# A change to a kernel

A Trainium2 kernel in raw Bass for eight cores. Each change is traced through the code before it is run; then its result is given, and at the end why.

## The inputs

The reference program's inputs, by name, type and shape, before any split over the cores:

~~~text
L0_attn_x: float32 [8, 512, 128]
L0_attn_Wq: float32 [128, 1024]
L0_attn_Wk: float32 [128, 1024]
L0_attn_Wv: float32 [128, 1024]
L0_attn_Wo: float32 [1024, 128]
L0_attn_rel_emb: float32 [32, 16]
L0_ffn_gate_w: float32 [2, 128]
L0_ffn_w1: float32 [2, 128, 512]
L0_ffn_b1: float32 [2, 512]
L0_ffn_w2: float32 [2, 512, 128]
L0_ffn_b2: float32 [2, 128]
L0_ffn_sw1: float32 [128, 512]
L0_ffn_sb1: float32 [512]
L0_ffn_sw2: float32 [512, 128]
L0_ffn_sb2: float32 [128]
L0_c: float32 [8, 128]
L0_wmod: float32 [128, 768]
~~~

## The kernel

This version passes the check below. Parts that the changes do not touch are left out, as marked.

~~~python
from contextlib import ExitStack
import numpy as np
import concourse.bass as bass
from concourse import mybir
F32 = mybir.dt.float32
F16 = mybir.dt.float16
BF16 = mybir.dt.bfloat16
ALU = mybir.AluOpType
ACT = mybir.ActivationFunctionType
AXX = mybir.AxisListType.X
CORES = 8
P = 128
S, D = 512, 128
H, DK = 16, 64
TPB = S // P
PAIRS = H // 2
# ... lines 17 to 22 left out
FAR = 91
BAND = 2 * FAR + P - 2
# ... lines 25 to 27 left out
K_HI, Q_HI, K_LO, Q_LO = range(4)
# ... lines 29 to 40 left out
WQ, WK, WV, WO = 0, P, 2 * P, 3 * P
W1 = PAIRS * PAIR_COLS
W2 = W1 + EXPERTS * HID
WCOLS = W2 + EXPERTS * HC * D
# ... lines 45 to 64 stand in the diff
    first = P * kt - FAR + 1
    q0, q1 = max(0, first), min(S, first + BAND)
    return q0, q1, q0 - first
# ... lines 68 to 94 left out
def adaln_program(nc, ins, consts, out):
# ... lines 96 to 100 left out
    with ctx:
# ... lines 102 to 104 left out
        def sem(name):
            return ctx.enter_context(nc.semaphore(name))
        twin = [ctx.enter_context(nc.psum_tensor(f"twin{i}", [P, 2 * S], F32)) for i in range(4)]
        bank = [twin[i // 2][:, i % 2 * S:i % 2 * S + S] for i in range(8)]
# ... lines 109 to 114 left out
        wqk_hi = sb("wqk_hi", [P, PAIRS * 2 * P], F16)
        w2_hi = sb("w2_hi", [P, WCOLS - W2], F16)
        w_lo = sb("w_lo", [P, WCOLS], F16)
        exp_bias = sb("exp_bias", [P, 1 + H * BAND])
# ... lines 119 to 124 left out
        probs = sb("probs", [P, 2 * TPB * S])
# ... lines 126 to 153 left out
        gate_diag = sb("gate_diag", [P, P])
# ... lines 155 to 159 left out
        ones = sb("ones", [P, P])
# ... lines 161 to 169 left out
        hid, hid_lo, xm = probs[:, 0:4 * S], probs_lo[:, 0:4 * S], probs_lo[:, 4 * S:8 * S]
        moe_T = sb("moe_T", [P, S])
        (tables_in, buckets_in, x_in, wmod_in, wmod_rest_in, indicator_in, keyrows_in, max_keys_in, bias_out, far_out,
         far_in, stored) = map(sem, ("tables_in", "buckets_in", "x_in", "wmod_in", "wmod_rest_in", "indicator_in",
                                     "keyrows_in", "max_keys_in", "bias_out", "far_out", "far_in", "stored"))
        spread_a = [sem("spread_a0"), sem("spread_a1")]
        spread_b = [sem("spread_b0"), sem("spread_b1")]
        first_spread = sem("first_spread")
        bias_in = [sem(f"bias_in{k}") for k in range(PAIRS)]
        w_in = [sem(f"w_in{k}") for k in range(PAIRS)]
        first_vo_in = sem("first_vo_in")
        ffn_in = [sem("ffn_in0"), sem("ffn_in1")]
        mrow_in = sem("mrow_in")
        first_topT_done, first_mrow_done, first_mrow_in = map(sem, ("first_topT_done", "first_mrow_done", "first_mrow_in"))
        exp_loaded, silu, mod_mm, mod_out, mod_ready = map(
            sem, ("exp_loaded", "silu", "mod_mm", "mod_out", "mod_ready"))
        rel_step, rel_turned, rel_mm, far_mm, bias_row = map(sem, ("rel_step", "rel_turned", "rel_mm", "far_mm", "bias_row"))
        far_step = sem("far_step")
        gates_ready, ffn_ready, gate_diff, gate_cast = sem("gates_ready"), sem("ffn_ready"), sem("gate_diff"), sem("gate_cast")
# ... lines 189 to 195 stand in the diff
              for ph in range(2)]
        (proj_done, scores_done, tops_done, top_done, topT_done, mrow_done, qkv_hi, qkv_lo, exp_done, band_done,
         lo_dve, lo_pool, pv_done, recip_done, norm_done, ctxT_done, ctx_out, wo_done) = map(
            sem, ("proj_done", "scores_done", "tops_done", "top_done", "topT_done", "mrow_done", "qkv_hi",
                  "qkv_lo", "exp_done", "band_done", "lo_dve", "lo_pool", "pv_done", "recip_done",
                  "norm_done", "ctxT_done", "ctx_out", "wo_done"))
        diag_done, spread_gate, wo_ready = sem("diag_done"), sem("spread_gate"), sem("wo_ready")
        ctx_right, attn_out, resid, x_kept = sem("ctx_right"), sem("attn_out"), sem("resid"), sem("x_kept")
        (gate_done, masked, up_done, hid_done, hid_lo_done, down_done, moe_done, moe_back, y_done) = map(
            sem, ("gate_done", "masked", "up_done", "hid_done", "hid_lo_done", "down_done", "moe_done", "moe_back",
                  "y_done"))
        block = ctx.enter_context(nc.Block())
        def st_bank(kt):
# ... lines 209 to 215 stand in the diff
            return s_twin(n, t)[:, hh * S:hh * S + S]
        def pv_bank(n, hh):
            return PROJ if n >= PAIRS - 2 and hh == 0 else PV
        CTX_BANKS = (TURN, PROJ)
        RESID_BANKS = (bank[3], bank[2])
        GATE_BANK, MOE_BANK = WOUT, PV
        UP_BANKS = (bank[0], bank[1], TURN)
        MOE_BACK = (PROJ, TURN)
        LN_BANKS = ((bank[0], bank[1]), (PROJ, TURN))
        LEFT, RIGHT = HALVES = slice(0, S // 2), slice(S // 2, S)
        LAST = PAIRS - 1
# ... lines 227 to 235 left out
        PROJECTIONS = FIRST_PROJECTIONS + [(n, k) for n in range(PAIRS) for k in range(3)
                                           if (n, k) not in FIRST_PROJECTIONS]
        COPIES = dict(zip(POOL_PARTS, (xn,)))
        def nth(n, k):
            return PROJECTIONS.index((n, k)) + 1
        def lo_part_done(n, k):
            for some, semaphore in ((ACT_PARTS, qkv_lo_act), (POOL_PARTS, qkv_lo_pool)):
                if (n, k) in some:
                    return semaphore, some.index((n, k)) + 1
            return qkv_lo, sum(p not in ACT_PARTS + POOL_PARTS for p in PROJECTIONS[:nth(n, k)])
        def projection_read(n, k):
            semaphore, count = lo_part_done(n, k)
            return (proj_copied if (n, k) in POOL_PARTS else semaphore), count
# ... lines 249 to 268 left out
        def biases_in(queue, n):
# ... lines 270 to 272 left out
            queue.dma_start(exp_bias[:, cols].rearrange("p (h c) -> p h c", h=2), toeplitz).then_inc(bias_in[n], 16)
# ... lines 274 to 276 left out
        def _(sp):
# ... lines 278 to 303 left out
            def spread_a_hi(n, h, signal):
                o, first = cols_a(n, h), part(n, K_HI).start
                sp.dma_start(op_a[0:DK, o:o + 2 * S], parts[h * DK:h * DK + DK, first:first + 2 * S]).then_inc(signal, 16)
            def spread_a_lo(n, h, signal):
                o, first = cols_a(n, h), part(n, K_HI).start
# ... lines 309 to 311 left out
            def spread_b_parts(n, h, signal):
                o, first = cols_b(n, h), part(n, Q_HI).start
                sp.dma_start(op_b[0:DK, o:o + 2 * S], parts[h * DK:h * DK + DK, first:first + 2 * S]).then_inc(signal, 16)
            def spread(n):
# ... lines 316 to 318 left out
                sp.wait_ge(*lo_part_done(n, 0))
                for h in range(2):
                    spread_a_lo(n, h, spread_a[n % 2])
                sp.wait_ge(*lo_part_done(n, 1))
# ... lines 323 to 332 left out
            sp.wait_ge(*lo_part_done(0, 0))
# ... lines 334 to 337 left out
            sp.wait_ge(*lo_part_done(0, 1))
# ... lines 339 to 361 left out
            for half in range(2):
                tiles = slice(half * TPB // 2, (half + 1) * TPB // 2)
                sp.wait_ge(y_done, half + 1)
                sp.dma_start(out_d[:, tiles, :], x[:, HALVES[half]].rearrange("p (t d) -> p t d", d=D)).then_inc(stored, 16)
            sp.wait_ge(stored, 32)
        @block.gpsimd
        def _(pool):
            def inverse_std(ph):
                pool.wait_ge(halves, 1)
                for half in range(2):
                    tiles = slice(2 * half, 2 * half + 2)
                    pool.wait_ge(ln[ph]["eps"], half + 1)
                    pool.tensor_tensor(rstd[:, tiles], var_eps[:, tiles], minus_half[:, tiles],
                                       ALU.pow).then_inc(ln[ph]["rstd"], 1)
            def pair_weights_lo(n, first=0, end=PAIR_COLS):
                if first == 0:
                    pool.wait_ge(wqk_hi_done, n + 1)
                    o = n * PAIR_COLS
                    mm = pool.tensor_tensor(w_lo[:, o:o + WV], w_raw[:, o:o + WV], qk_hi(n, 0, 2), ALU.subtract)
                if end > WV:
                    pool.wait_ge(*pair_loaded(n, WV))
                    o = n * PAIR_COLS + WV
                    mm = pool.tensor_tensor(w_lo[:, o:o + P], w_raw[:, o:o + P], w_top(o), ALU.subtract)
                mm.then_inc(w_lo_pool, 1)
            def far_constants():
                both, lo, rows = far[:, 0:2], far[:, 2:4], far[:, 4:6]
# ... lines 388 to 390 left out
                pool.tensor_tensor(lo, both, far_hi[:, :], ALU.subtract).then_inc(far_step, 1)
                pool.tensor_scalar(rows, far_hi[:, :], part_hi, None, ALU.mult)
                pool.wait_ge(far_step, 4)
                pool.tensor_scalar(both, lo, part_lo, None, ALU.mult).then_inc(far_step, 1)
                pool.wait_ge(far_step, 5)
                pool.tensor_tensor(rows, both, rows, ALU.add).then_inc(far_step, 1)
            def lo_part(n, k):
                pool.wait_ge(proj_copied, POOL_PARTS.index((n, k)) + 1)
# ... lines 399 to 409 left out
            pool.memset(ones[:, :], 1.0)
            inverse_std(0)
            pair_weights_lo(0, 0, WV)
            pool.wait_ge(tables_in, 16)
            far_constants()
            pair_weights_lo(0, WV)
# ... lines 416 to 433 stand in the diff
                                       ALU.subtract).then_inc(lo_pool, 1)
            def ffn_weights_lo(k):
                block = FFN_ORDER[k]
                o = W1 + block * PAIR_COLS
                cols = slice(o, o + PAIR_COLS)
                if o < W2:
                    pool.wait_ge(ffn_in[0], 16)
                    top = w_top(o, PAIR_COLS)
                else:
                    pool.wait_ge(ffn_hi_done, k // 2 + 1)
                    top = w2_hi[:, o - W2:o - W2 + PAIR_COLS]
                pool.tensor_tensor(w_lo[:, cols], w_raw[:, cols], top, ALU.subtract).then_inc(ffn_lo_done, 1)
# ... lines 446 to 450 left out
            def expert_constants():
                pool.wait_ge(gate_cast, 2)
                pool.tensor_tensor(gate_lo[:, :], gate32[:, :], gate_hi[:, :], ALU.subtract)
                pool.wait_ge(gates_ready, 1)
                pool.tensor_scalar(b2g[:, :], gates[:, 1:2], b2_sum[:, 1:2], None, ALU.mult).then_inc(ffn_ready, 1)
# ... lines 456 to 469 stand in the diff
                ffn_weights_lo(k)
        @block.scalar
        def _(act):
# ... lines 473 to 475 left out
            act.activation(cT[:, 2:3], minus_half[:, 0:1], ACT.Exp).then_inc(exp_loaded, 1)
            act.wait_ge(tables_in, 16)
            act.activation(cT[:, 1:2], tables[:, T_C:T_C + 1], ACT.Exp, scale=-1.0).then_inc(silu, 1)
# ... lines 479 to 483 left out
            def ffn_weights_hi(k):
                o = (FFN_ORDER[2 * k + 1] - FFN_BLOCKS // 2) * PAIR_COLS
# ... lines 486 to 488 left out
            def modulate_hi(ph, shift, scale):
                s = ln[ph]
                for half, psum in enumerate(LN_BANKS[ph]):
# ... lines 492 to 499 left out
            def exponentials(n, hh, kts):
                for kt in kts:
                    if kt == 0 and n > 0:
                        act.wait_ge(pv_done, 2 * n - 1 + hh)
                        act.wait_ge(lo_dve, lo_count(dve_lo_tiles, n - 1, hh))
# ... lines 505 to 511 stand in the diff
            def v_hi_part(n):
                act.wait_ge(proj_done, nth(n, 2))
                o = (n % RING) * 2 * TPB * VP
                act.activation(v_hi[:, o:o + 2 * TPB * VP].rearrange("p (a c) -> p a c", c=VP)[:, :, 0:DK],
                               proj_bank(n, 2)[:, :].rearrange("p (a c) -> p a c", c=DK), ACT.Copy).then_inc(qkv_hi, 1)
            def lo_part(n, k):
                act.wait_ge(rest_done, ACT_PARTS.index((n, k)) + 1)
# ... lines 519 to 526 left out
            def max_rows_out(n):
# ... lines 528 to 530 left out
                act.activation(max_row[:, :], TURN[0:2 * TPB, 0:P], ACT.Copy, scale=-1.0 / M_SCALE).then_inc(mrow_done, 1)
            def context_out(n):
                act.wait_ge(ctxT_done, n + 1)
                act.activation(ctxT[:, :], TURN[:, :], ACT.Copy).then_inc(ctx_out, 1)
# ... lines 535 to 537 left out
            act.activation(eb_row[:, :], WOUT[0:H, 0:OFFS], ACT.Exp).then_inc(bias_row, 1)
# ... lines 539 to 549 left out
            exponentials(0, 0, (0, 1))
            pair_hi_part(2, 0)
            exponentials(0, 0, (2,))
            pair_hi_part(2, 1)
            exponentials(0, 0, (3,))
            qk_weights_hi(3)
            act.wait_ge(ones_in_v, 1)
            v_hi_part(0)
            exponentials(0, 1, (0,))
            max_rows_out(1)
            exponentials(0, 1, (1,))
            v_hi_part(1)
            exponentials(0, 1, (2, 3))
            v_hi_part(2)
            for it in range(1, PAIRS):
                project = it + 2 < PAIRS
                exponentials(it, 0, (0, 1))
                if project:
                    pair_hi_part(it + 2, 0)
                if it + 3 < PAIRS:
                    qk_weights_hi(it + 3)
                if it == LAST:
# ... lines 572 to 596 stand in the diff
            act.wait_ge(ffn_ready, 1)
            for c in range(CHUNKS):
                e = (2, 0, 1)[c // HC]
# ... lines 600 to 614 left out
        def _(dve):
# ... lines 616 to 642 left out
            def normalise_rows(ph, tiles=range(TPB)):
                for t in tiles:
                    dve.wait_ge(ln[ph]["rstd"], t // 2 + 1)
                    dve.tensor_scalar(xn[:, t * P:t * P + P], row_tile(ph, t), mean_var[:, 2 * t:2 * t + 1],
                                      rstd[:, t:t + 1], ALU.subtract, ALU.mult).then_inc(ln[ph]["xn"], 1)
            def half_order(ph):
                return (1, 0) if ph == 0 else (0, 1)
            def modulated_rows(ph, shift, scale):
                for half in half_order(ph):
# ... lines 652 to 656 left out
                    dve.tensor_scalar(h32[:, cols], psum[:, cols], mod[:, scale:scale + 1], mod[:, shift:shift + 1],
                                      ALU.mult, ALU.add).then_inc(ln[ph]["h32"], 1)
            def modulated_lo(ph):
                for i, half in enumerate(half_order(ph)):
                    dve.wait_ge(ln[ph]["hi"], 2)
                    dve.wait_ge(ln[ph]["h32"], i + 1)
                    dve.tensor_tensor(hT_lo[:, HALVES[half]], h32[:, HALVES[half]], hT_hi[:, HALVES[half]],
                                      ALU.subtract).then_inc(ln[ph]["lo"], 1)
            def gates_from_mod():
                raw, size, sign = mod[:, 2:6:3], gates[:, 2:4], gates[:, 4:6]
                dve.wait_ge(mod_out, 1)
                dve.tensor_scalar(size, raw, -1.0, None, ALU.mult)
                dve.tensor_scalar(sign, raw, 0.0, 2.0, ALU.is_ge, ALU.mult)
                dve.tensor_scalar(mod[:, 4:5], mod[:, 4:5], 1.0, None, ALU.add)
                dve.drain()
                dve.tensor_tensor(size, size, raw, ALU.max)
                dve.tensor_scalar(sign, sign, -1.0, None, ALU.add)
                dve.drain()
                dve.tensor_scalar(size, size, 0.25, None, ALU.max)
                dve.drain()
                dve.tensor_tensor(gates[:, 0:2], size, sign, ALU.mult).then_inc(gates_ready, 1)
# ... lines 678 to 689 left out
            dve.tensor_tensor(cT[:, 1:2], tables[:, T_C:T_C + 1], cT[:, 2:3], ALU.mult).then_inc(silu, 1)
# ... lines 691 to 702 left out
            dve.tensor_tensor(far_of[:, :].rearrange("p (g h) -> p g h", g=2),
                              TURN[:, 0:H].rearrange("p (g h) -> p g h", g=2),
                              head_is.unsqueeze(1).to_broadcast([P, 2, HALF]), ALU.mult).then_inc(far_step, 1)
# ... lines 706 to 710 left out
            for g in range(2):
                dve.tensor_scalar(far_stage[:, g * S:g * S + S], indicator[:, :], far[:, 4 + g:5 + g], None,
                                  ALU.mult).then_inc(far_step, 1)
            def first_tops(hh):
                for t in range(TPB):
                    c = hh * TPB + t
                    dve.wait_ge(tops_done, c + 1)
                    dve.reduce_max(row_max[:, c:c + 1], FIRST_BANKS[t][:, :], AXX).then_inc(top_done, 1)
            def tops(n, t):
                if t == 0:
                    dve.wait_ge(topT_done, n)
                dve.wait_ge(tops_done, 8 * n + 2 * t + 2)
# ... lines 723 to 739 stand in the diff
                dve.wait_ge(qkv_hi, nth(n, k))
                dve.tensor_tensor(parts[:, part(n, LO_PART[k])], proj_bank(n, k)[:, :], parts[:, part(n, HI_PART[k])],
                                  ALU.subtract).then_inc(qkv_lo, 1)
            def v_lo_part(n):
                dve.wait_ge(qkv_hi, nth(n, 2))
                o, ol = (n % RING) * 2 * TPB * VP, (n % RING) * 2 * TPB * DK
                dve.tensor_tensor(v_lo[:, ol:ol + 2 * TPB * DK].rearrange("p (a c) -> p a c", c=DK),
                                  proj_bank(n, 2)[:, :].rearrange("p (a c) -> p a c", c=DK),
                                  v_hi[:, o:o + 2 * TPB * VP].rearrange("p (a c) -> p a c", c=VP)[:, :, 0:DK],
                                  ALU.subtract).then_inc(qkv_lo, 1)
            def gate_out_weights():
                for n in (LAST - 1, LAST):
                    dve.wait_ge(*pair_loaded(n, WO))
                dve.wait_ge(spread_gate, 1)
                weights = w_raw[:, (LAST - 1) * PAIR_COLS:(LAST + 1) * PAIR_COLS].rearrange("p (n c) -> p n c", n=2)
                dve.tensor_tensor(wo_gated[:, :].rearrange("p (n c) -> p n c", n=2), weights[:, :, WO:WO + P],
                                  TURN[:, 0:P].unsqueeze(1).to_broadcast([P, 2, P]), ALU.mult).then_inc(wo_ready, 1)
            def pv_tiles(n, hh):
                return pv_bank(n, hh)[:, 0:TPB * (DK + 1)].rearrange("p (t c) -> p t c", c=DK + 1)
            def reciprocals(n, hh):
                dve.wait_ge(pv_done, 2 * n + hh + 1)
                if 2 * n + hh > 0:
                    dve.wait_ge(norm_done, 2 * n + hh)
                dve.reciprocal(recip[:, :].unsqueeze(2), pv_tiles(n, hh)[:, :, DK:DK + 1]).then_inc(recip_done, 1)
            def normalise(n, hh, tiles=slice(0, TPB)):
                dve.wait_ge(recip_done, 2 * n + hh + 1)
                if hh == 0 and n > 0:
                    dve.wait_ge(ctxT_done, n)
                count = tiles.stop - tiles.start
                dve.tensor_tensor(ctx_n[:, :].rearrange("p (t c) -> p t c", c=P)[:, tiles, hh * DK:hh * DK + DK],
                                  pv_tiles(n, hh)[:, tiles, 0:DK],
                                  recip[:, tiles].unsqueeze(2).to_broadcast([P, count, DK]),
                                  ALU.mult).then_inc(norm_done, 1)
            first_tops(0)
            first_tops(1)
# ... lines 775 to 829 stand in the diff
            normalise(LAST, 1, slice(0, TPB // 2))
            normalise(LAST, 1, slice(TPB // 2, TPB))
            dve.wait_ge(ctxT_done, LAST + 2)
# ... lines 833 to 837 left out
            def mask(e, k):
# ... lines 839 to 841 left out
                dve.scalar_tensor_tensor(xm[:, o:o + S], GATE_BANK[:, :], 0.0, src[:, :],
                                         ALU.is_gt if e == 1 else ALU.is_le, ALU.mult).then_inc(masked, 1)
# ... lines 844 to 855 left out
            for half, source in enumerate(MOE_BACK):
# ... lines 857 to 861 left out
        def _(pe):
            def keep_warm(o, count):
                for _ in range(count):
# ... lines 865 to 868 left out
            def turn_rows(ph, half):
                for t in range(half * TPB // 2, (half + 1) * TPB // 2):
                    pe.wait_ge(ln[ph]["xn"], t + 1)
                    mm = pe.transpose(LN_BANKS[ph][half][:, t * P:t * P + P], xn[:, t * P:t * P + P], ident)
                mm.then_inc(ln[ph]["xT"], 1)
# ... lines 874 to 886 left out
            pe.matmul(TURN[:, 0:H], select, rel[:, :], start=True, stop=True).then_inc(far_mm, 1)
# ... lines 888 to 891 left out
            def wait_bank(n, k):
                before = [p for p in PROJECTIONS if nth(*p) < nth(n, k) and proj_bank(*p) is proj_bank(n, k)]
                if before:
                    pe.wait_ge(*projection_read(*before[-1]))
# ... lines 896 to 901 left out
            def v_passes(n, start):
                c = w_cols(n, WV)
                pe.wait_ge(*pair_split(n, WV))
                for t in range(TPB):
# ... lines 906 to 909 left out
                    mm = pe.matmul(o, hT_lo[:, rows], w_top(c.start), start=False, stop=t == TPB - 1)
                return mm
            def project(n, k):
                wait_bank(n, k)
                (v_passes(n, True) if k == 2 else q_or_k_passes(n, k, True)).then_inc(proj_done, 1)
            def project_hi(n, k):
                wait_bank(n, k)
                pe.wait_ge(wqk_hi_done, n + 1)
                mm = pe.matmul(proj_bank(n, k)[:, :], qk_hi(n, k), hT_hi[:, :], start=True, stop=True)
                mm.then_inc(proj_done, 1)
            def project_rest(n, k):
                pe.wait_ge(qkv_hi, nth(n, k))
                if k == 2:
# ... lines 923 to 926 left out
                    mm = v_passes(n, False)
                else:
                    pe.matmul(proj_bank(n, k)[:, :], minus_ident[:, :], parts[:, part(n, HI_PART[k])],
                              start=True, stop=False)
                    mm = q_or_k_passes(n, k, False)
                mm.then_inc(rest_done, 1)
            def first_rough_scores(hh, t):
                if hh == 1:
                    pe.wait_ge(top_done, TPB if t == 2 else t + 1)
                elif t == 0:
                    pe.wait_ge(qkv_hi, 2)
                elif t == 3:
                    pe.wait_ge(ln[0]["h32"], 2)
                head, q = slice(hh * DK, hh * DK + DK), part(0, Q_HI).start + t * P
                pe.matmul(FIRST_BANKS[t][:, :], parts[head, q:q + P], parts[head, part(0, K_HI)],
                          start=True, stop=True).then_inc(tops_done, 1)
# ... lines 943 to 949 stand in the diff
                if t == 0:
                    pe.wait_ge(qkv_hi, nth(n, 1))
                q = part(n, Q_HI).start + t * P
                for hh in range(2):
                    head = slice(hh * DK, hh * DK + DK)
                    pe.matmul(s_bank(n, t, hh)[:, :], parts[head, q:q + P], parts[head, part(n, K_HI)],
                              start=True, stop=True).then_inc(tops_done, 1)
            def scores(n, hh, kt):
# ... lines 958 to 963 stand in the diff
                    pe.wait_ge(*spread_a_done(n))
                if (n, hh, kt) == (0, 0, 1):
                    pe.wait_ge(mod_out, 1)
                a, b = cols_a(n, hh), cols_b(n, hh)
                keys, queries = op_a[:, a + kt * P:a + kt * P + P], op_a[:, a + S:a + 2 * S]
                pe.matmul(st_bank(kt)[:, :], keys, queries, start=True, stop=False)
                if kt == 0 and hh == 0:
                    if n == 0:
                        pe.wait_ge(first_mrow_in, 16)
                    else:
                        pe.wait_ge(*spread_b_done(n))
                        pe.wait_ge(mrow_in, 32 * n + 16)
                if (n, hh, kt) == (0, 1, 0):
                    pe.wait_ge(*spread_b_done(0))
                    pe.wait_ge(mrow_in, 16)
                keys, queries = op_b[0:B_ROWS, b + S + kt * P:b + S + kt * P + P], op_b[0:B_ROWS, b:b + S]
                pe.matmul(st_bank(kt)[:, :], keys, queries, start=False, stop=True).then_inc(scores_done, 1)
            def turn_tops(n):
                pe.wait_ge(top_done, 8 * n + 8)
                if n >= 3:
                    pe.wait_ge(ctx_out, n - 2)
# ... lines 985 to 1004 stand in the diff
                        vh, vl = v_hi[:, a * VP:a * VP + DK + 1], v_lo[:, a * DK:a * DK + DK]
                        pcol = (hh * TPB + kt) * S + t * P
                        p_hi = probs[:, pcol:pcol + P].bitcast(BF16)[:, 1:2 * P:2]
                        pe.matmul(pv_bank(n, hh)[:, o:o + DK + 1], p_hi, vh, start=kt == 0, stop=False)
# ... lines 1009 to 1015 stand in the diff
            def attend_last():
                n, hh = LAST, 1
                for kt in range(TPB):
                    for tiles, done in ((dve_lo_tiles(n, hh), lo_dve), (pool_lo_tiles(n, hh), lo_pool)):
                        if kt in tiles:
                            before = lo_count(dve_lo_tiles if done is lo_dve else pool_lo_tiles, n, 0)
                            pe.wait_ge(done, before + tiles.index(kt) + 1)
                    a = ((n % RING) * TPB + kt) * 2 + hh
                    vh, vl = v_hi[:, a * VP:a * VP + DK + 1], v_lo[:, a * DK:a * DK + DK]
                    for t in range(TPB):
                        o, pcol = t * (DK + 1), (hh * TPB + kt) * S + t * P
                        p_hi = probs[:, pcol:pcol + P].bitcast(BF16)[:, 1:2 * P:2]
                        pe.matmul(pv_bank(n, hh)[:, o:o + DK + 1], p_hi, vh, start=kt == 0 and t == 0, stop=False)
                        pe.matmul(pv_bank(n, hh)[:, o:o + DK], p_hi, vl, start=False, stop=False)
                        mm = pe.matmul(pv_bank(n, hh)[:, o:o + DK + 1], probs_lo[:, pcol:pcol + P], vh, start=False,
                                       stop=kt == TPB - 1 and t == TPB - 1)
                mm.then_inc(pv_done, 1)
# ... lines 1033 to 1040 stand in the diff
                    pe.wait_ge(ctx_out, n)
                for t in range(TPB):
                    mm = pe.transpose(TURN[:, t * P:t * P + P], ctx_n[:, t * P:t * P + P], ident)
                mm.then_inc(ctxT_done, 1)
            def out_product(n):
                o = n * PAIR_COLS + WO
                pe.wait_ge(ctx_out, n + 1)
                pe.matmul(WOUT[:, :], w_raw[:, o:o + P], ctxT[:, :], start=n == 0, stop=n == LAST - 2).then_inc(wo_done, 1)
            def token_product(n, half):
                for t in range(half * TPB // 2, (half + 1) * TPB // 2):
                    cols = slice(t * P, t * P + P)
                    mm = pe.matmul(RESID_BANKS[half][:, cols], ctxT[:, cols],
                                   wo_gated[:, (n - LAST + 1) * P:(n - LAST + 2) * P],
                                   start=False, stop=n == LAST and t % (TPB // 2) == 1)
                return mm
# ... lines 1056 to 1059 left out
            keep_warm(TURN, WARM_HEAD[4])
            for t in range(TPB):
                first_rough_scores(0, t)
            pe.wait_ge(ln[0]["lo"], 2)
# ... lines 1064 to 1067 left out
            pe.wait_ge(top_done, TPB)
# ... lines 1069 to 1072 left out
            project(1, 0)
            project(1, 1)
            pe.wait_ge(wmod_rest_in, 16)
            pe.wait_ge(top_done, 2 * TPB)
            for i in range(2, 6):
                mm = modulation(i)
            mm.then_inc(mod_mm, 1)
            pe.wait_ge(first_mrow_done, 1)
            turn_tops(0)
            rough_scores(1, 0)
            pe.wait_ge(bias_row, 1)
            rough_scores(1, 1)
# ... lines 1085 to 1088 left out
            scores(0, 0, 0)
            scores(0, 0, 1)
            rough_scores(1, 2)
            project(2, 0)
            scores(0, 0, 2)
            rough_scores(1, 3)
            project(2, 1)
            scores(0, 0, 3)
            project(0, 2)
            rough_scores(2, 0)
            scores(0, 1, 0)
            turn_tops(1)
            scores(0, 1, 1)
            project(1, 2)
            scores(0, 1, 2)
            rough_scores(2, 1)
# ... lines 1105 to 1152 stand in the diff
            pe.wait_ge(ctx_out, LAST)
            for half in range(2):
                token_product(LAST - 1, half)
            for half in range(2):
                pe.wait_ge(norm_done, 2 * LAST + 2 + half)
                for t in range(half * TPB // 2, (half + 1) * TPB // 2):
                    mm = pe.transpose(CTX_BANKS[half][:, t * P:t * P + P], ctx_n[:, t * P:t * P + P], ident)
                mm.then_inc(ctxT_done, 1)
            for half, (signal, count) in enumerate(((ctx_out, PAIRS), (ctx_right, 1))):
# ... lines 1162 to 1166 left out
                token_product(LAST, half).then_inc(resid, 1)
# ... lines 1168 to 1171 left out
            def up(c, passes=("hi", "lo")):
# ... lines 1173 to 1188 left out
                if "lo" in passes:
# ... lines 1190 to 1209 left out
            pe.wait_ge(ln[1]["lo"], 2)
# ... lines 1211 to 1218 left out
            for t in range(TPB):
# ... lines 1220 to 1222 left out
                mm = pe.transpose(o[:, t * P:t * P + P], moe_T[:, t * P:t * P + P], ident)
                if t % 2 == 1:
                    mm.then_inc(moe_back, 1)
# ... lines 1226 to 1260 left out
~~~

## The check

Each version is built for the chip and then run in the instruction-level simulator with its race detector on. The run must end, and the outputs must be finite and agree with the reference within bounds. A version can fail by a data race, a semaphore race, a deadlock, NaN or inf, wrong values, a read of memory that it has not written, or a refusal by the build. The simulator fills memory that was never written with NaN and refuses most reads of bytes that still belong to an earlier tile. The race detector takes semaphore waits and drains, with what follows from them, as order. Queue order serves between TensorE's matmuls and transposes, except in the row-tile case below; on another engine it does not order a compute instruction's write after an earlier compute instruction's read, whatever the distance. It also counts as data races, when nothing orders them, two engines on one PSUM bank and 32-partition quadrant, reads included; two matmuls from different row tiles of one tiling mode into one bank and quadrant; and two Pool instructions in which different Q7 cores both read or both write the same 16 partitions, the cores being counted from each operand's start partition. A wait on an engine's compute instruction covers its earlier compute instructions. Most reads of SBUF or PSUM bytes last written under another tensor's name are refused, padding included.

## Change 1, to the kernel above

~~~diff
--- before.py
+++ after.py
@@ -45,20 +45,15 @@
 FFN_BLOCKS = (WCOLS - W1) // PAIR_COLS
 WARM = (8, 3)
 WARM_HEAD = (11, 3, 2, 2, 4, 3)
-POOL_LO = ((2, 3), (2, 3))
-POOL_LO_BUT_LAST, POOL_LO_LAST = ((), ()), ((), (1,))
+POOL_LO = ((0, 1, 2, 3), (0, 1, 2, 3))
+POOL_LO_BUT_LAST, POOL_LO_LAST = ((0, 2), (0, 2)), ((0, 2), (0, 2))
 ACT_PARTS = ((0, 0), (0, 1))
 POOL_PARTS = ((1, 1),)
-DVE_BAND_LAST = (2, 3)
 FFN_ORDER = (2, 5, 0, 3, 1, 4)
 def pool_lo_tiles(n, hh):
     return {PAIRS - 2: POOL_LO_BUT_LAST, PAIRS - 1: POOL_LO_LAST}.get(n, POOL_LO)[hh]
 def dve_lo_tiles(n, hh):
     return [kt for kt in range(TPB) if kt not in pool_lo_tiles(n, hh)]
-def dve_bands(n, hh):
-    return DVE_BAND_LAST if (n, hh) == (PAIRS - 1, 1) else ()
-def pool_bands(n, hh):
-    return [kt for kt in range(TPB) if kt not in dve_bands(n, hh)]
 def lo_count(tiles, n, hh):
     return sum(len(tiles(i, j)) for i in range(n + 1) for j in range(2) if (i, j) <= (n, hh))
 def band_of(kt):
@@ -189,7 +184,7 @@
         wqk_hi_done, w_lo_pool = sem("wqk_hi_done"), sem("w_lo_pool")
         minus_filled, rest_done, qkv_lo_act = sem("minus_filled"), sem("rest_done"), sem("qkv_lo_act")
         proj_copied, qkv_lo_pool = sem("proj_copied"), sem("qkv_lo_pool")
-        band_dve = sem("band_dve")
+        exp_band = sem("exp_band")
         ffn_hi_done, ffn_lo_done = sem("ffn_hi_done"), sem("ffn_lo_done")
         ones_in_v, halves, idle_filled = sem("ones_in_v"), sem("halves"), sem("idle_filled")
         ln = [{k: sem(f"ln{ph}_{k}") for k in ("stats", "aggr", "eps", "rstd", "xn", "xT", "h32", "hi", "lo")}
@@ -209,7 +204,7 @@
             return bank[kt % 2]
         PV, PROJ, TURN, WOUT = bank[4], bank[5], bank[6], bank[7]
         FIRST_BANKS = (bank[2], bank[3], TURN, bank[1])
-        IDLE_ROUGH = ((1, 1), (1, 3), (2, 1), (2, 3), (3, 1))
+        IDLE_ROUGH = ((1, 1), (1, 3), (2, 1), (2, 3))
         def s_twin(n, t):
             return twin[3 if (n, t) in IDLE_ROUGH else 1]
         def s_bank(n, t, hh):
@@ -416,18 +411,10 @@
             pair_weights_lo(1)
             pair_weights_lo(2)
             lo_part(1, 1)
-            def numerators(n, hh):
-                if hh == 0:
-                    pool.wait_ge(bias_in[n], 16)
-                g2 = (2 * n + hh + 1) * BAND
-                for kt in pool_bands(n, hh):
-                    q0, q1, c0 = band_of(kt)
+            def lower_parts(n, hh):
+                for kt in pool_lo_tiles(n, hh):
                     o = (hh * TPB + kt) * S
                     pool.wait_ge(exp_done, 8 * n + 4 * hh + kt + 1)
-                    pool.tensor_tensor(probs[:, o + q0:o + q1], probs[:, o + q0:o + q1],
-                                       exp_bias[:, g2 - c0:g2 - c0 - (q1 - q0):-1], ALU.mult).then_inc(band_done, 1)
-                for kt in pool_lo_tiles(n, hh):
-                    o = (hh * TPB + kt) * S
                     pool.wait_ge(band_done, 8 * n + 4 * hh + kt + 1)
                     pool.tensor_tensor(probs_lo[:, o:o + S], probs[:, o:o + S],
                                        probs[:, o:o + S].bitcast(BF16)[:, 1:2 * S:2],
@@ -456,14 +443,19 @@
             for it in range(PAIRS):
                 if it == 4:
                     gate_difference()
-                if it == LAST:
-                    ffn_weights_lo(0)
-                numerators(it, 0)
+                lower_parts(it, 0)
                 if it + 3 < PAIRS:
                     pair_weights_lo(it + 3)
-                numerators(it, 1)
+                if it == LAST - 2:
+                    ffn_weights_lo(0)
+                if it == LAST - 1:
+                    ffn_weights_lo(1)
+                    ffn_weights_lo(2)
+                lower_parts(it, 1)
+                if it == LAST - 1:
+                    ffn_weights_lo(3)
             expert_constants()
-            for k in range(1, FFN_BLOCKS - 1):
+            for k in range(4, FFN_BLOCKS - 1):
                 ffn_weights_lo(k)
             inverse_std(1)
             for k in range(FFN_BLOCKS - 1, FFN_BLOCKS):
@@ -505,7 +497,12 @@
                         act.wait_ge(lo_pool, lo_count(pool_lo_tiles, n - 1, hh))
                     o = (hh * TPB + kt) * S
                     act.wait_ge(scores_done, 8 * n + 4 * hh + kt + 1)
-                    act.activation(probs[:, o:o + S], st_bank(kt)[:, :], ACT.Exp).then_inc(exp_done, 1)
+                    q0, q1, _ = band_of(kt)
+                    for a, b in ((0, q0), (q1, S)):
+                        if a < b:
+                            outside = act.activation(probs[:, o + a:o + b], st_bank(kt)[:, a:b], ACT.Exp)
+                    outside.then_inc(exp_done, 1)
+                    act.activation(st_bank(kt)[:, q0:q1], st_bank(kt)[:, q0:q1], ACT.Exp).then_inc(exp_band, 1)
             def pair_hi_part(n, k):
                 act.wait_ge(proj_done, nth(n, k))
                 act.activation(parts[:, part(n, HI_PART[k])], proj_bank(n, k)[:, :], ACT.Copy).then_inc(qkv_hi, 1)
@@ -572,25 +569,29 @@
                     act.wait_ge(gates_ready, 1)
                     act.activation(gate_diag[:, :], ident, ACT.Copy, scale=gates[:, 0:1]).then_inc(diag_done, 1)
                 exponentials(it, 0, (2, 3))
+                exponentials(it, 1, (0,))
                 if project:
                     pair_hi_part(it + 2, 1)
-                exponentials(it, 1, (0, 1))
                 if it < LAST:
                     max_rows_out(it + 1)
-                exponentials(it, 1, (2, 3))
+                exponentials(it, 1, (1,))
+                if it < LAST:
+                    context_out(it - 1)
+                exponentials(it, 1, (2,))
+                if project:
+                    v_hi_part(it + 2)
+                exponentials(it, 1, (3,))
                 if it == 5:
                     act.wait_ge(gate_diff, 1)
                     act.activation(gate_hi[:, :], ones[:, :], ACT.Copy, scale=gate_step[:, 0:1]).then_inc(gate_cast, 1)
                     act.activation(gate32[:, :], ones[:, :], ACT.Copy, scale=gate_step[:, 0:1]).then_inc(gate_cast, 1)
                 if 4 <= it < 7:
                     ffn_weights_hi(it - 4)
-                if project:
-                    v_hi_part(it + 2)
                 if it == LAST:
                     act.wait_ge(wo_done, PAIRS - 2)
                     for half in HALVES:
                         act.activation(attn_T[:, half], WOUT[:, half], ACT.Copy, scale=gates[:, 0:1]).then_inc(attn_out, 1)
-                context_out(it - 1)
+                    context_out(it - 1)
             act.wait_ge(ctxT_done, LAST + 1)
             act.activation(ctxT[:, LEFT], TURN[:, LEFT], ACT.Copy).then_inc(ctx_out, 1)
             modulate_hi(1, 3, 4)
@@ -723,17 +724,17 @@
                 dve.reduce_max(row_max[:, t:t + TPB + 1:TPB], s_twin(n, t)[:, :].rearrange("p (h c) -> p h c", c=S),
                                AXX).then_inc(top_done, 2)
             def band(n, hh, kt):
+                if (hh, kt) == (0, 0):
+                    dve.wait_ge(bias_in[n], 16)
                 q0, q1, c0 = band_of(kt)
                 o, g2 = (hh * TPB + kt) * S, (2 * n + hh + 1) * BAND
-                dve.wait_ge(exp_done, 8 * n + 4 * hh + kt + 1)
-                dve.tensor_tensor(probs[:, o + q0:o + q1], probs[:, o + q0:o + q1],
-                                  exp_bias[:, g2 - c0:g2 - c0 - (q1 - q0):-1], ALU.mult).then_inc(band_dve, 1)
+                dve.wait_ge(exp_band, 8 * n + 4 * hh + kt + 1)
+                dve.tensor_tensor(probs[:, o + q0:o + q1], st_bank(kt)[:, q0:q1],
+                                  exp_bias[:, g2 - c0:g2 - c0 - (q1 - q0):-1], ALU.mult).then_inc(band_done, 1)
             def lo(n, hh, kt):
                 o = (hh * TPB + kt) * S
-                if kt in dve_bands(n, hh):
-                    dve.wait_ge(band_dve, dve_bands(n, hh).index(kt) + 1)
-                else:
-                    dve.wait_ge(band_done, 8 * n + 4 * hh + kt + 1)
+                dve.wait_ge(exp_done, 8 * n + 4 * hh + kt + 1)
+                dve.wait_ge(band_done, 8 * n + 4 * hh + kt + 1)
                 dve.tensor_tensor(probs_lo[:, o:o + S], probs[:, o:o + S],
                                   probs[:, o:o + S].bitcast(BF16)[:, 1:2 * S:2], ALU.subtract).then_inc(lo_dve, 1)
             def pair_lo_part(n, k):
@@ -775,55 +776,72 @@
             pair_lo_part(1, 0)
             dve.wait_ge(mod_mm, 2)
             dve.tensor_copy(mod[:, 2:6], bank[1][:, 2:6]).then_inc(mod_out, 1)
+            def scaled_context(n, hh):
+                reciprocals(n, hh)
+                normalise(n, hh)
             tops(1, 0)
             tops(1, 1)
+            band(0, 0, 0)
             tops(1, 2)
+            band(0, 0, 1)
             pair_lo_part(2, 0)
+            band(0, 0, 2)
             tops(1, 3)
+            band(0, 0, 3)
             pair_lo_part(2, 1)
             v_lo_part(0)
-            for kt in dve_lo_tiles(0, 0):
-                lo(0, 0, kt)
+            band(0, 1, 0)
             tops(2, 0)
+            band(0, 1, 1)
             v_lo_part(1)
+            band(0, 1, 2)
+            band(0, 1, 3)
             tops(2, 1)
-            for i, kt in enumerate(dve_lo_tiles(0, 1)):
-                lo(0, 1, kt)
-                if i == 0:
-                    v_lo_part(2)
-            for it in range(1, PAIRS):
-                project, rate = it + 2 < PAIRS, it < LAST
-                if rate:
-                    tops(it + 1, 2)
-                reciprocals(it - 1, 0)
-                normalise(it - 1, 0)
-                if it == LAST:
-                    gates_from_mod()
-                if project:
-                    pair_lo_part(it + 2, 0)
-                if rate:
-                    tops(it + 1, 3)
-                for i, kt in enumerate(dve_lo_tiles(it, 0)):
-                    lo(it, 0, kt)
-                    if it == LAST and i == 1:
-                        reciprocals(it - 1, 1)
-                        normalise(it - 1, 1)
-                        gate_out_weights()
-                if it < LAST:
-                    reciprocals(it - 1, 1)
-                if project:
-                    pair_lo_part(it + 2, 1)
-                    tops(it + 2, 0)
-                if it < LAST:
-                    normalise(it - 1, 1)
-                if project:
-                    tops(it + 2, 1)
-                for i, kt in enumerate(dve_lo_tiles(it, 1)):
-                    if kt in dve_bands(it, 1):
-                        band(it, 1, kt)
-                    lo(it, 1, kt)
-                    if project and i == 0:
-                        v_lo_part(it + 2)
+            v_lo_part(2)
+            for it in range(1, LAST - 1):
+                scaled_context(it - 1, 0)
+                band(it, 0, 0)
+                band(it, 0, 1)
+                tops(it + 1, 2)
+                pair_lo_part(it + 2, 0)
+                band(it, 0, 2)
+                band(it, 0, 3)
+                tops(it + 1, 3)
+                scaled_context(it - 1, 1)
+                band(it, 1, 0)
+                pair_lo_part(it + 2, 1)
+                band(it, 1, 1)
+                tops(it + 2, 0)
+                band(it, 1, 2)
+                v_lo_part(it + 2)
+                band(it, 1, 3)
+                tops(it + 2, 1)
+            def bands_and_lower_part(n, hh, first):
+                for kt in (first, first + 1):
+                    band(n, hh, kt)
+                lo(n, hh, first + 1)
+            n = LAST - 1
+            scaled_context(n - 1, 0)
+            band(n, 0, 0)
+            band(n, 0, 1)
+            tops(LAST, 2)
+            lo(n, 0, 1)
+            band(n, 0, 2)
+            band(n, 0, 3)
+            tops(LAST, 3)
+            lo(n, 0, 3)
+            scaled_context(n - 1, 1)
+            bands_and_lower_part(n, 1, 0)
+            bands_and_lower_part(n, 1, 2)
+            n = LAST
+            scaled_context(n - 1, 0)
+            gates_from_mod()
+            bands_and_lower_part(n, 0, 0)
+            bands_and_lower_part(n, 0, 2)
+            scaled_context(n - 1, 1)
+            gate_out_weights()
+            bands_and_lower_part(n, 1, 0)
+            bands_and_lower_part(n, 1, 2)
             reciprocals(LAST, 0)
             normalise(LAST, 0)
             reciprocals(LAST, 1)
@@ -943,7 +961,7 @@
             def rough_scores(n, t):
                 if (n, t) in ((1, 0), (2, 0)):
                     pe.wait_ge(top_done, 8 * n - 2)
-                elif (n, t) in ((1, 1), (2, 1), (3, 1)):
+                elif (n, t) in ((1, 1), (2, 1)):
                     pe.wait_ge(mrow_done, n)
                 else:
                     pe.wait_ge(top_done, 8 * n + 2 * t - 2 * (n in (1, 2)))
@@ -958,6 +976,7 @@
                 idx = 8 * n + 4 * hh + kt
                 if idx >= 2:
                     pe.wait_ge(exp_done, idx - 1)
+                    pe.wait_ge(band_done, idx - 1)
                 if (n, hh, kt) == (0, 0, 0):
                     pe.wait_ge(first_spread, 3 * 16)
                 elif kt == 0 and hh == (n == 0):
@@ -985,20 +1004,20 @@
                 elif n > 1:
                     pe.wait_ge(mrow_done, n)
                 pe.transpose(TURN[0:2 * TPB, 0:P], row_max[:, :], ident).then_inc(topT_done, 1)
-            def attend(n, hh):
-                pe.wait_ge(lo_dve, lo_count(dve_lo_tiles, n, hh))
-                pe.wait_ge(lo_pool, lo_count(pool_lo_tiles, n, hh))
-                pe.wait_ge(band_done, lo_count(pool_bands, n, hh))
-                if n >= PAIRS - 2:
-                    pe.wait_ge(*lo_part_done(LAST, 2))
-                    pe.wait_ge(norm_done, 2 * n + hh - 1)
-                else:
-                    pe.wait_ge(*lo_part_done(n, 2))
-                    if n == 0 and hh == 0:
-                        pe.wait_ge(*projection_read(2, 1))
-                    if 2 * n + hh > 0:
-                        pe.wait_ge(norm_done, 2 * n + hh)
-                for t in range(TPB):
+            def attend(n, hh, tiles=range(TPB)):
+                if tiles[0] == 0:
+                    pe.wait_ge(lo_dve, lo_count(dve_lo_tiles, n, hh))
+                    pe.wait_ge(lo_pool, lo_count(pool_lo_tiles, n, hh))
+                    if n >= PAIRS - 2:
+                        pe.wait_ge(*lo_part_done(LAST, 2))
+                        pe.wait_ge(norm_done, 2 * n + hh - 1)
+                    else:
+                        pe.wait_ge(*lo_part_done(n, 2))
+                        if n == 0 and hh == 0:
+                            pe.wait_ge(*projection_read(2, 1))
+                        if 2 * n + hh > 0:
+                            pe.wait_ge(norm_done, 2 * n + hh)
+                for t in tiles:
                     o = t * (DK + 1)
                     for kt in range(TPB):
                         a = ((n % RING) * TPB + kt) * 2 + hh
@@ -1009,7 +1028,8 @@
                         pe.matmul(pv_bank(n, hh)[:, o:o + DK], p_hi, vl, start=False, stop=False)
                         mm = pe.matmul(pv_bank(n, hh)[:, o:o + DK + 1], probs_lo[:, pcol:pcol + P], vh, start=False,
                                        stop=kt == TPB - 1)
-                mm.then_inc(pv_done, 1)
+                if tiles[-1] == TPB - 1:
+                    mm.then_inc(pv_done, 1)
             def keep_x(half):
                 pe.wait_ge(top_done, 8 * PAIRS)
                 pe.matmul(RESID_BANKS[half][:, HALVES[half]], ident, x[:, HALVES[half]], start=True, stop=False)
@@ -1033,8 +1053,6 @@
             def turn_context(n):
                 pe.wait_ge(norm_done, 2 * n + 2)
                 pe.wait_ge(mrow_done, min(n + 3, PAIRS))
-                if n == 0:
-                    pe.wait_ge(top_done, 8 * 3 + 4)
                 if n == LAST - 1:
                     pe.wait_ge(wo_ready, 1)
                 if n > 0:
@@ -1105,48 +1123,56 @@
             scores(0, 1, 3)
             attend(0, 0)
             project(2, 2)
-            for it in range(1, PAIRS):
-                more, rate = it + 2 < PAIRS, it < LAST
+            FRONT, BACK = range(TPB // 2), range(TPB // 2, TPB)
+            for it in range(1, LAST):
+                more = it + 2 < PAIRS
                 scores(it, 0, 0)
-                if rate:
-                    rough_scores(it + 1, 2)
+                if it >= 2:
+                    out_product(it - 2)
                 scores(it, 0, 1)
+                rough_scores(it + 1, 2)
                 if more:
                     project(it + 2, 0)
-                if it == LAST:
-                    attend(it - 1, 1)
                 scores(it, 0, 2)
-                if rate:
-                    rough_scores(it + 1, 3)
+                attend(it - 1, 1, FRONT)
                 scores(it, 0, 3)
-                if it < LAST:
-                    attend(it - 1, 1)
+                rough_scores(it + 1, 3)
+                attend(it - 1, 1, BACK)
+                scores(it, 1, 0)
                 if more:
                     project(it + 2, 1)
-                if it == LAST:
-                    keep_x(0)
-                    pe.wait_ge(diag_done, 1)
-                    pe.wait_ge(ctx_out, LAST - 1)
-                    pe.matmul(TURN[:, 0:P], ones[:, :], gate_diag[:, :], start=True, stop=True).then_inc(spread_gate, 1)
-                scores(it, 1, 0)
-                if rate:
-                    turn_tops(it + 1)
+                turn_tops(it + 1)
                 scores(it, 1, 1)
                 if more:
                     rough_scores(it + 2, 0)
-                if it >= 2:
-                    out_product(it - 2)
+                turn_context(it - 1)
                 scores(it, 1, 2)
+                if more:
+                    project(it + 2, 2)
+                attend(it, 0, FRONT)
                 scores(it, 1, 3)
-                if it == LAST:
-                    keep_x(1)
                 if more:
                     rough_scores(it + 2, 1)
-                    project(it + 2, 2)
-                attend(it, 0)
-                if it < LAST:
-                    turn_context(it - 1)
+                attend(it, 0, BACK)
+            scores(LAST, 0, 0)
+            out_product(LAST - 2)
+            scores(LAST, 0, 1)
+            scores(LAST, 0, 2)
+            attend(LAST - 1, 1, FRONT)
+            scores(LAST, 0, 3)
+            attend(LAST - 1, 1, BACK)
+            keep_x(0)
+            pe.wait_ge(diag_done, 1)
+            pe.wait_ge(ctx_out, LAST - 1)
+            pe.matmul(TURN[:, 0:P], ones[:, :], gate_diag[:, :], start=True, stop=True).then_inc(spread_gate, 1)
+            scores(LAST, 1, 0)
+            scores(LAST, 1, 1)
+            scores(LAST, 1, 2)
+            scores(LAST, 1, 3)
+            keep_x(1)
+            attend(LAST, 0)
             pe.wait_ge(exp_done, 8 * PAIRS)
+            pe.wait_ge(band_done, 8 * PAIRS)
             pe.wait_ge(top_done, 8 * PAIRS)
             turn_context(LAST - 1)
             attend_last()
~~~

### Trace

1. Hunks in order.
- Constants: `POOL_LO` gives Pool all four tiles, and the last two pairs give it tiles 0 and 2. `dve_bands` and `pool_bands` go.
- `band_dve` becomes `exp_band`.
- `IDLE_ROUGH` loses (3,1), which moves from banks 6-7 to banks 2-3.
- Pool: `numerators` becomes `lower_parts` (no band product), and FFN low parts move earlier.
- ACT: `exponentials` writes columns outside the band to `probs` (`exp_done`) and the band in place in `st_bank(kt)` (`exp_band`). `context_out` and `v_hi_part` move earlier.
- DVE: `band` reads PSUM and `exp_bias`, writes `probs`, increments `band_done`. The schedule is written out.
- PE: `scores` also waits on `band_done`; `attend` takes a tile range; one `turn_context` wait goes; the loop is reordered.

2. Band ranges. `first = P * kt - FAR + 1` gives -90, 38, 166, 294, and BAND is 182+126 = 308. The bands are [0,218), [38,346), [166,474), [294,512). The outside pieces are [218,512); [0,38) and [346,512); [0,166) and [474,512); [0,294). Is `outside` ever unset or a column unwritten? Each tile has at least one piece, and pieces plus band fill 512 columns. The unsignalled first piece precedes the signalled one on ACT, and a wait covers earlier instructions.

3. Banks 0 and 1 now have three users. Can PE overwrite a band that DVE is reading? Tile idx waits `band_done, idx - 1`, which is tile idx-2, the last user of that bank. The band on DVE waited `exp_band`, which follows both ACT reads. ACT's next tile is in the other bank and its reuse goes through `scores_done`. So ACT, DVE and PE never meet in one bank. After the last tile, `pe.wait_ge(band_done, 8 * PAIRS)` guards later uses of banks 0 and 1 on PE.

4. Operands. ACT writes fp32 to PSUM, which the PSUM page allows. DVE's product has one PSUM input and one SBUF input, within the limit of one PSUM tensor input. Pool reads only SBUF. All legal.

5. `probs` reuse. Does DVE's band write have an order after old readers? ACT at kt 0 waits `pv_done, 2 * n - 1 + hh`, `lo_dve` and `lo_pool` for pair n-1; `exp_band` follows those. For n=1, hh=0 the counts are 1, 0 and 4. A wait for 0 is met at once. For `probs_lo`, Pool and DVE wait `exp_done`, behind the same waits.

6. Does `attend` see complete numerators now that its own `band_done` wait is gone? For n<6 Pool waits `exp_done` and `band_done` on all four tiles before `lo_pool`. For n=6 and 7 Pool covers 0 and 2, DVE's `lo` covers 1 and 3 with the same two waits. `lo` also waits for DVE's own band write. `attend_last` waits per tile. Closed. BACK always follows its FRONT on PE, whose matmuls run in order, and `pv_done` is on BACK only, when `tiles[-1]` is 3.

7. Counter order: `band_done` needs bands by (n, hh, kt). The written DVE schedule gives 000, 001, 002, 003, 010 to 013, then each pair in order up to (7,1,3). `qkv_lo` still sees (2,0), (2,1), v0, v1, v2, then k 0, 1, 2 per pair; `qkv_hi` on ACT keeps the same order.

8. Rough scores. (3,1) waits `top_done` 26, so tops(3,0) has left banks 2-3; (3,2) waits 28. (2,1) and (2,3) remain in banks 6-7. The removed wait for 28 in `turn_context(0)` protected only (3,1) there; `turn_tops(2)` waits 24, which covers (2,3), before `turn_context(0)` on PE and before `out_product(0)` starts WOUT.

9. TURN and `ctxT`. In trip `it`, `turn_tops(it+1)` precedes `turn_context(it-1)`, which waits `mrow_done` it+2. Next trip, `turn_tops(it+2)` waits `ctx_out` it. `context_out` has no wait on `wo_done`; is `ctxT` overwritten under `out_product`? `out_product(it-2)` stands before `turn_context(it-1)` on PE, whose completion ACT awaits. Pair 6 has the same order after `out_product(5)`.

10. Deadlock, prelude. scores(0,0,2) needs band 000, behind tops(1,1) only. tops(1,2) needs rough(1,2), issued before scores(0,0,2). tops(1,3) and v0 follow PE work already issued. `v_lo_part(2)` needs project(2,2), behind attend(0,0), whose Pool parts need bands 000 to 003, earlier on DVE. It moves.

11. Trip 1. scores(1,0,2) needs band 100, behind `scaled_context(0,0)` and `pv_done` 1. attend(0,1,BACK) comes before scores(1,1,0), so `scaled_context(0,1)` can finish. scores(1,1,1) needs band 103, before that context. `turn_context(0)` needs norm 2 and `mrow_done` 3; ACT reaches `max_rows_out(2)` after tile (1,1,0) and project(3,1), both issued. scores(1,1,2) needs band 110, after the context. tops(3,0) has its rough product before it. `context_out(0)` and `v_hi_part(3)` each follow PE work that precedes what ACT does next. Trips 2 to 5 repeat this.

12. Trips 6 and 7. attend(6,0,FRONT) needs `lo_dve` through lo(6,0,3), before `scaled_context(5,1)`. In trip 7, scores(7,0,2) needs only band 700; attend(6,1) then completes. `spread_gate` needs `diag_done`, from ACT after `gates_ready`, which follows `scaled_context(6,0)`. It is signalled before scores(7,1,0), so `gate_out_weights` passes before band 710 and scores(7,1,2) finds `band_done` 61. `turn_context(6)` has norm 14, `wo_ready` and `ctx_out` 6.

13. V ring: `v_hi_part(it+2)` still follows tile (it,1,0), whose `pv_done` 2·it retires attend(it-1,1). The `parts` writes still follow the scores of pair `it`.

14. Pool FFN: block k=1 in trip 6 needs `ffn_hi_done` 1, given by ACT in trip 4; k=3 needs 2, given in trip 5. k=0 in trip 5 needs `ffn_in[0]`; the SP lines that issue that load, and those that issue `bias_in`, are left out, so their place cannot be confirmed.

15. Weighing: no fault was found. The riskiest new access is DVE's read of the scores bank while PE refills it, closed by `pe.wait_ge(band_done, idx - 1)`. What remains is a hang through unseen load order. The forecast is a pass.

Verdict before the run: it passes the check (chance of passing: 86 in 100).

### Result

The version passed the check. It also gave the right result on a Trainium2 chip.

## Why change 1 passed

A near version failed with a data race:

~~~text
PsumBankConflict: PSUM bank conflict (core 0): DVE READ(twin0) and the earlier Activation READ(twin0) both use PSUM bank 0, partitions 0-31, and nothing orders them: the earlier instruction is Activation instruction #22 and engine DVE is only synchronized with Activation instructions through #21.
Prior Instruction I-474 : ACT Activation out=[dt.float32@probs_set+218:[[4096, 128], [1, 294]]] in=[dt.float32@twin0_set+218:[[1024, 128], [1, 294]], 0, 1, 0] func=ActivationFunctionType.Exp  update:S[exp_done]++1
[cut]
~~~

From that version to this one:

~~~diff
--- before.py
+++ after.py
@@ -499,9 +499,9 @@
                     act.wait_ge(scores_done, 8 * n + 4 * hh + kt + 1)
                     q0, q1, _ = band_of(kt)
-                    act.activation(st_bank(kt)[:, q0:q1], st_bank(kt)[:, q0:q1], ACT.Exp).then_inc(exp_band, 1)
                     for a, b in ((0, q0), (q1, S)):
                         if a < b:
                             outside = act.activation(probs[:, o + a:o + b], st_bank(kt)[:, a:b], ACT.Exp)
                     outside.then_inc(exp_done, 1)
+                    act.activation(st_bank(kt)[:, q0:q1], st_bank(kt)[:, q0:q1], ACT.Exp).then_inc(exp_band, 1)
             def pair_hi_part(n, k):
                 act.wait_ge(proj_done, nth(n, k))
~~~

The easiest place to break is the scores bank, now read by ACT and DVE. `exponentials` issues the outside pieces, then the in-place band:

`act.activation(st_bank(kt)[:, q0:q1], st_bank(kt)[:, q0:q1], ACT.Exp).then_inc(exp_band, 1)`

Of ACT's semaphores, DVE's `band` waits only for `exp_band`. A wait on an engine's compute instruction covers its earlier compute instructions (the check's rule), so with the band last one wait covers every ACT read of that bank. `pe.wait_ge(band_done, idx - 1)` then holds PE's refill.

The near version issued the band first. Its message shows the gap: ACT instruction #22 reads columns 218 to 511 of twin0 (294 columns, `update:S[exp_done]++1`), the outside piece for a kt 0 tile, while DVE is synchronized only through #21, likely the band instruction. DVE's columns are different, but the bank and partitions are the same; the checker counts two reads as a conflict. The PSUM page agrees and measured ScalarE-read against VectorE-read raising `PSUM_COLLISION` on every execute. The near version on a chip: not run.

The trace in hindsight. Step 3 decided it: "which follows both ACT reads" closes the pair that failed in the near version, though step 15 ranks PE's refill as riskiest. Its "both" fits kt 0 and 3 only: at kt 1 and 2 there are two outside pieces, so ACT reads the bank three times, and the band is still the last.

Step 10 is false in "behind tops(1,1) only": `tops(1, 0)` also stands ahead of `band(0, 0, 0)`, and that band waits for `bias_in`. The absence of a cycle holds.

Step 13 is false in "The `parts` writes still follow the scores of pair `it`": `pair_hi_part(it + 2, 0)` follows only `exponentials(it, 0, (0, 1))`, and the printed `scores` products read `op_a` and `op_b`.

Step 13 also rests on the unprinted `RING`, step 7 on the unprinted `FIRST_PROJECTIONS`. Step 14's doubt about unseen loads is settled by the completed run.

To carry over. When a change lets two engines read one PSUM bank, check that what the second engine waits for covers the first engine's last access of that bank, even if the columns differ and both only read.
